# A change to a kernel

A Trainium2 kernel in Tile for eight cores. Each change is traced through the code before it is run; then its result is given, and at the end why.

## The reference

~~~python
import numpy as np
import jax
import jax.numpy as jnp
def _softmax(x, axis=-1):
    return jax.nn.softmax(x, axis=axis)
def _gelu(x):
    return jax.nn.gelu(x, approximate=True)
def _silu(x):
    return jax.nn.silu(x)
def _sigmoid(x):
    return jax.nn.sigmoid(x)
def _layernorm(x, axis=-1, eps=1e-05):
    m = jnp.mean(x, axis=axis, keepdims=True)
    v = jnp.var(x, axis=axis, keepdims=True)
    return (x - m) / jnp.sqrt(v + eps)
def _scatter_add(tgt, idx, src, axis=0):
    return tgt.at[idx].add(src)
def _segment_sum(src, seg, n):
    return jax.ops.segment_sum(src, seg, n)
kernel_name = 'mk_adaln_d1_jaxref_r4_8f7cc7'
def setup_float32(seed: int=0):
    np.random.seed(seed)
    _w = jnp.asarray
    def _L0_attn_setup():
        import jax, jax.numpy as jnp
        import numpy as np
        import math
        DIM = 256
        H = 16
        DK = DIM // H
        SEG = 128
        NN = 2
        DIL = 4
        B, L = (2, 2048)
        def _attn(q, k, v):
            scores = jnp.einsum('bshqd,bshkd->bshqk', q, k) / math.sqrt(q.shape[-1])
            a = jax.nn.softmax(scores, axis=-1)
            return jnp.einsum('bshqk,bshkd->bshqd', a, v)
        key = jax.random.key(0)
        ks = jax.random.split(key, 9)
        scale = 1.0 / math.sqrt(DIM)
        def lin(k):
            return jax.random.normal(k, (DIM, DIM), jnp.float32) * scale
        return {'x': jax.random.normal(ks[0], (B, L, DIM), jnp.float32), 'Wq': lin(ks[1]), 'bq': jnp.zeros((DIM,), jnp.float32), 'Wk': lin(ks[2]), 'bk': jnp.zeros((DIM,), jnp.float32), 'Wv': lin(ks[3]), 'bv': jnp.zeros((DIM,), jnp.float32), 'Wo': lin(ks[4]), 'bo': jnp.zeros((DIM,), jnp.float32)}
    _L0_attn_in = _L0_attn_setup()
    def _L0_ffn_setup():
        import jax, jax.numpy as jnp
        import numpy as np
        B, N, D, E, R, K = (4, 512, 256, 8, 64, 2)
        key = jax.random.key(0)
        ks = jax.random.split(key, 5)
        scale = 0.02
        return {'x': jax.random.normal(ks[0], (B, N, D), dtype=jnp.float32), 'gate_w': jax.random.normal(ks[1], (D, E), dtype=jnp.float32) * scale, 'Wu': jax.random.normal(ks[2], (E, D, R), dtype=jnp.float32) * scale, 'Wv': jax.random.normal(ks[3], (E, D, R), dtype=jnp.float32) * scale, 'Wo': jax.random.normal(ks[4], (E, R, D), dtype=jnp.float32) * scale}
    _L0_ffn_in = _L0_ffn_setup()
    _L0_c = _w((lambda *s: np.random.randn(*s).astype(np.float32) * 0.05)(8, 256))
    _L0_wmod = _w((lambda *s: np.random.randn(*s).astype(np.float32) * 0.05)(256, 6 * 256) * 256 ** (-0.5))
    _d = {'L0_attn_x': _L0_attn_in['x'], 'L0_attn_Wq': _L0_attn_in['Wq'], 'L0_attn_bq': _L0_attn_in['bq'], 'L0_attn_Wk': _L0_attn_in['Wk'], 'L0_attn_bk': _L0_attn_in['bk'], 'L0_attn_Wv': _L0_attn_in['Wv'], 'L0_attn_bv': _L0_attn_in['bv'], 'L0_attn_Wo': _L0_attn_in['Wo'], 'L0_attn_bo': _L0_attn_in['bo'], 'L0_ffn_gate_w': _L0_ffn_in['gate_w'], 'L0_ffn_Wu': _L0_ffn_in['Wu'], 'L0_ffn_Wv': _L0_ffn_in['Wv'], 'L0_ffn_Wo': _L0_ffn_in['Wo'], 'L0_c': _L0_c, 'L0_wmod': _L0_wmod}
    _x0 = _d['L0_attn_x']
    _d['L0_attn_x'] = jax.random.normal(jax.random.fold_in(jax.random.key(0), 1), (8, 2048, 256), dtype=_x0.dtype)
    del _x0
    return _d
def reference_float32(L0_attn_x, L0_attn_Wq, L0_attn_bq, L0_attn_Wk, L0_attn_bk, L0_attn_Wv, L0_attn_bv, L0_attn_Wo, L0_attn_bo, L0_ffn_gate_w, L0_ffn_Wu, L0_ffn_Wv, L0_ffn_Wo, L0_c, L0_wmod):
    def _L0_attn_ref(x, Wq, bq, Wk, bk, Wv, bv, Wo, bo):
        import jax, jax.numpy as jnp
        import numpy as np
        import math
        DIM = 256
        H = 16
        DK = DIM // H
        SEG = 128
        NN = 2
        DIL = 4
        B, L = (2, 2048)
        def _attn(q, k, v):
            scores = jnp.einsum('bshqd,bshkd->bshqk', q, k) / math.sqrt(q.shape[-1])
            a = jax.nn.softmax(scores, axis=-1)
            return jnp.einsum('bshqk,bshkd->bshqd', a, v)
        Bx, Lx, C = x.shape
        pad = -Lx % SEG
        def proj_chunk(W, b):
            t = x @ W + b
            t = jnp.pad(t, ((0, 0), (0, pad), (0, 0)))
            S = t.shape[1] // SEG
            t = t.reshape(Bx, S, SEG, H, DK)
            return t.transpose(0, 1, 3, 2, 4)
        q = proj_chunk(Wq, bq)
        k = proj_chunk(Wk, bk)
        v = proj_chunk(Wv, bv)
        S = q.shape[1]
        out = _attn(q, k, v)
        dil_idx = jnp.arange(0, SEG, DIL)
        kd = k[:, :, :, dil_idx, :]
        vd = v[:, :, :, dil_idx, :]
        seg_ids = jnp.arange(S)
        w = 1.0 / (2 * NN)
        for off in range(1, NN + 1):
            for sign in (-1, 1):
                n = seg_ids + sign * off
                valid = (n >= 0) & (n < S)
                nc = jnp.clip(n, 0, S - 1)
                cross = _attn(q, kd[:, nc], vd[:, nc])
                out = out + jnp.where(valid[None, :, None, None, None], cross * w, 0.0)
        out = out.transpose(0, 1, 3, 2, 4).reshape(Bx, S * SEG, C)
        out = out[:, :Lx, :]
        return out @ Wo + bo
    def _L0_ffn_ref(x, gate_w, Wu, Wv, Wo):
        import jax, jax.numpy as jnp
        import numpy as np
        B, N, D, E, R, K = (4, 512, 256, 8, 64, 2)
        logits = jnp.einsum('bnd,de->bne', x, gate_w)
        topv, topi = jax.lax.top_k(logits, K)
        w = jax.nn.softmax(topv, axis=-1)
        u = jnp.einsum('bnd,edr->bner', x, Wu)
        v = jnp.einsum('bnd,edr->bner', x, Wv)
        s = jax.nn.silu(u) * v
        Y = jnp.einsum('bner,erd->bned', s, Wo)
        y_sel = jnp.take_along_axis(Y, topi[..., None], axis=2)
        out = jnp.einsum('bnkd,bnk->bnd', y_sel, w)
        return out
    x = L0_attn_x
    mod = (_silu(L0_c) @ L0_wmod).reshape(L0_c.shape[0], 6, 1, -1)
    sa, ca, ga, sb, cb, gb = (mod[:, 0], mod[:, 1], mod[:, 2], mod[:, 3], mod[:, 4], mod[:, 5])
    ga = (2 * (ga >= 0) - 1) * jnp.maximum(jnp.abs(ga), 0.25)
    gb = (2 * (gb >= 0) - 1) * jnp.maximum(jnp.abs(gb), 0.25)
    h = _layernorm(x, axis=-1) * (1 + ca) + sa
    x = x + ga * _L0_attn_ref(h, L0_attn_Wq, L0_attn_bq, L0_attn_Wk, L0_attn_bk, L0_attn_Wv, L0_attn_bv, L0_attn_Wo, L0_attn_bo)
    h = _layernorm(x, axis=-1) * (1 + cb) + sb
    x = x + gb * _L0_ffn_ref(h, L0_ffn_gate_w, L0_ffn_Wu, L0_ffn_Wv, L0_ffn_Wo)
    return x
_drawn_inputs = setup_float32
def setup_float32(seed=0):
    import zlib
    import numpy as np
    out = dict(_drawn_inputs(seed))
    spreads = {'L0_attn_bq': (0.0, 0.8),
     'L0_attn_bk': (0.0, 0.8),
     'L0_attn_bv': (0.0, 0.1),
     'L0_attn_bo': (0.0, 0.332)}
    factors = {'L0_ffn_gate_w': 8.0, 'L0_ffn_Wu': 8.0, 'L0_ffn_Wv': 8.0, 'L0_ffn_Wo': 8.0}
    for name, (base, spread) in spreads.items():
        noise = np.random.default_rng([zlib.crc32(name.encode()), seed]).standard_normal(out[name].shape)
        drawn = base * np.exp(spread * noise) if base else spread * noise
        out[name] = jnp.asarray(drawn.astype(out[name].dtype))
    for name, factor in factors.items():
        out[name] = (out[name] * factor).astype(out[name].dtype)
    return out
def setup_inputs():
    return {k: jnp.asarray(v).astype(jnp.bfloat16) for k, v in setup_float32(0).items()}
def reference(**inputs):
    out = reference_float32(**{k: v.astype(jnp.float32) for k, v in inputs.items()})
    return jax.tree.map(lambda v: v.astype(jnp.bfloat16), out)
~~~

## The kernel

This version passes the check below. Parts that the changes do not touch are left out, as marked.

~~~python
import ml_dtypes
import numpy as np
import concourse.bass as bass
from concourse import mybir
from concourse.libnrt import (
    PhysicalAddress,
    get_dma_mask_from_physical,
    logical_to_physical_core_id,
)
BF = mybir.dt.bfloat16
F32 = mybir.dt.float32
U32 = mybir.dt.uint32
# ... lines 13 to 21 left out
BATCH = {39: (0, 1), 57: (2, 3)}
# ... lines 23 to 28 left out
def kernel(tc, ins, outs):
# ... lines 30 to 32 left out
    V, S, G, T = nc.vector, nc.scalar, nc.gpsimd, nc.tensor
# ... lines 34 to 45 left out
    ident_d = nc.inline_tensor(idn.astype(bf), "ident")
    sel_d = nc.inline_tensor(sel_np.astype(bf), "sel")
    cst_d = nc.inline_tensor(cst_np, "cst")
    import contextlib
    with contextlib.ExitStack() as ex:
        cp = ex.enter_context(tc.sbuf_pool(name="const", bufs=1))
        wk = ex.enter_context(tc.sbuf_pool(name="work", bufs=2))
        psS = ex.enter_context(tc.psum_pool(name="psS", bufs=4))
        psO = ex.enter_context(tc.psum_pool(name="psO", bufs=2))
        psM = ex.enter_context(tc.psum_pool(name="psM", bufs=2))
        rp = ex.enter_context(tc.tile_pool(name="rp", bufs=1, space=bass.MemoryType.DRAM))
        dr = ex.enter_context(tc.tile_pool(name="dr", bufs=2, space=bass.MemoryType.DRAM))
        def const(shape, dt, name):
            return cp.tile(shape, dt, name=name)
        x_sb = const([128, NSEG, 256], BF, "x_sb")
        c_col = const([128, 2], BF, "c_col")
        wmod = const([128, 2, 1536], BF, "wmod")
        wq = const([128, 2, 256], BF, "wq")
        wkk = const([128, 2, 256], BF, "wkk")
        wv = const([128, 2, 256], BF, "wv")
        wo = const([128, 2, 256], BF, "wo")
        bcols = const([128, 4, 2], BF, "bcols")
        bo_b = const([128, 256], BF, "bo_b")
        gw = const([128, 2, 8], BF, "gw")
        wu = const([128, 2, 8, 64], BF, "wu")
        wvf = const([128, 2, 8, 64], BF, "wvf")
        wof = const([128, 4, 256], BF, "wof")
        cst = const([128, 12], F32, "cst")
        idt = const([128, 2, 128], BF, "idt")
        sel = const([8, 4, 128], BF, "sel")
        ident, ident4 = idt[:, 0], idt[:, 1]
        mE, mO, epsc = cst[:, 0:1], cst[:, 1:2], cst[:, 2:3]
        iota8 = cst[:, 4:12]
        bq, bk, bv, bo_c = (bcols[:, i] for i in range(4))
        D = nc.sync.dma_start
        wmod_d = ins["L0_wmod"].rearrange("(k p) n -> p k n", p=128)
        def load_x(g):
            D(x_sb[:, g * 4:(g + 1) * 4, :],
              x_d[0, g * 512:(g + 1) * 512, :].rearrange("(t p) c -> p t c", p=128))
        def load_w(t, n):
            D(t[:], ins["L0_attn_" + n].rearrange("(k p) n -> p k n", p=128))
        S.dma_start(c_col[:], ins["L0_c"][0, :].rearrange("(k p) -> p k", p=128))
        S.dma_start(cst[:], cst_d[:])
        load_x(0)
        S.dma_start(wmod[:, :, 0:512], wmod_d[:, :, 0:512])
        D(idt[:], ident_d[:].rearrange("p (i q) -> p i q", i=2))
        S.preload_act_table_set("natural_log_exp_and_others")
        load_w(wkk, "Wk")
        for i, n in enumerate(("bq", "bk")):
            G.dma_start(bcols[:, i], ins["L0_attn_" + n].rearrange("(k p) -> p k", p=128))
        load_w(wq, "Wq")
        load_w(wv, "Wv")
        load_x(1)
        D(wmod[:, :, 512:1024], wmod_d[:, :, 512:1024])
        load_w(wo, "Wo")
        D(wmod[:, :, 1024:1536], wmod_d[:, :, 1024:1536])
        for i, n in enumerate(("bv", "bo")):
            G.dma_start(bcols[:, 2 + i], ins["L0_attn_" + n].rearrange("(k p) -> p k", p=128))
        D(bo_b[:], ins["L0_attn_bo"][:].partition_broadcast(128))
        D(gw[:], ins["L0_ffn_gate_w"].rearrange("(k p) n -> p k n", p=128))
        D(wof[:], ins["L0_ffn_Wo"].rearrange("(m e) r n -> (e r) m n", e=2))
        load_x(2)
        load_x(3)
        for k in range(2):
            D(wu[:, k], ins["L0_ffn_Wu"][:, k * 128:(k + 1) * 128, :].rearrange("e p r -> p e r"))
            D(wvf[:, k], ins["L0_ffn_Wv"][:, k * 128:(k + 1) * 128, :].rearrange("e p r -> p e r"))
        D(sel[:], sel_d[:])
        kT = const([128, 2, 2048], BF, "kT")
        kd = const([128, 2, 19, 2, 32], BF, "kd")
        qEO = const([128, 2, NSEG, 2, 128], BF, "qEO")
        v_sb = const([128, NSEG, NH, 17], BF, "v_sb")
        VD = const([128, NSEG, 4, NH * 17], BF, "VD")
        xT = const([128, NSEG, 2, 128], BF, "xT")
        VDh = VD.rearrange("p s g (h d) -> p s g h d", d=17)
        V.memset(kd[:, :, 0:3, 0], 0.0)
        V.memset(kd[:, :, 16:19, 1], 0.0)
        V.memset(v_sb[:, :, :, 16:17], 1.0)
        def zero_vd(eng, segs):
            for s in segs:
                eng.memset(VD[:, s], 0.0)
# ... lines 126 to 133 stand in the diff
        schl = const([128, 2, 2], BF, "schl")
        schf = const([128, 2, 2], F32, "schf")
        mod = const([128, 12], F32, "mod")
        ca = const([128, 2], F32, "ca")
        cb = const([128, 2], F32, "cb")
        bqkf = const([128, 2, 2], F32, "bqkf")
        bqf, bkf = bqkf[:, 0], bqkf[:, 1]
        S.activation(ec[:], c_col[:], ACT.Exp, scale=-1.0)
        V.tensor_scalar(ec[:], ec[:], 1.0, None, ALU.add)
        V.reciprocal(rc[:], ec[:])
        V.tensor_tensor(scf[:], c_col[:], rc[:], ALU.mult)
        V.tensor_copy(schl[:, :, 0], scf[:])
        V.tensor_tensor(schl[:, :, 1], scf[:], schl[:, :, 0], ALU.subtract)
        def mod_cols(j0, j1):
            pm = psM.tile([128, 512], F32, name="pm", tag="m")
            for j in range(j0, j1):
                for k in range(2):
                    T.matmul(pm[:, 2 * (j - j0):2 * (j - j0) + 2], wmod[:, k, j * 128:(j + 1) * 128], schl[:, k],
                             start=k == 0, stop=k == 1)
            V.tensor_reduce(mod[:, j0:j1], pm[:, 0:2 * (j1 - j0)].rearrange("p (j i) -> p j i", i=2), AX.X, ALU.add)
        mod_cols(0, 4)
        sa, sb = mod[:, 0:2], mod[:, 6:8]
        V.tensor_scalar(ca[:], mod[:, 2:4], 1.0, None, ALU.add)
        def ln_scale(mv, n, name):
            ln = wk.tile([128, n], F32, name=name + "_ln")
            rs = wk.tile([128, n], F32, name=name + "_rs")
            nm = wk.tile([128, n], F32, name=name + "_nm")
            S.activation(ln[:], mv[:, :, 1], ACT.Ln, bias=epsc)
            S.activation(rs[:], ln[:], ACT.Exp, scale=-0.5)
            V.scalar_tensor_tensor(nm[:], mv[:, :, 0], -1.0, rs[:], ALU.mult, ALU.mult)
            return rs, nm
        def ln_apply(eng, src_of, n, mv, name):
            rs, nm = ln_scale(mv, n, name)
            xh = wk.tile([128, n, 256], BF, name=name + "_xh")
            for t in range(n):
                eng.tensor_scalar(xh[:, t], src_of(t), rs[:, t:t + 1], nm[:, t:t + 1], ALU.mult, ALU.add)
            return xh, rs
        def transpose_mod(xh, hT, ct, n, scale, bias, on_act=False):
            pt = psM.tile([128, n * 128], BF, name="pt", tag="m")
            for t in range(n):
                T.transpose(pt[:, t * 128:(t + 1) * 128], xh[:, t, ct * 128:(ct + 1) * 128], ident)
            if on_act:
# ... lines 176 to 181 stand in the diff
            for t in range(4):
                V.bn_stats(st[:, t], x_sb[:, g * 4 + t])
                V.bn_aggr(mv[:, t], st[:, t])
            return mv
        def qkv(g):
            first = g == 0
# ... lines 188 to 250 stand in the diff
        bvb = const([128, 2, 128], BF, "bvb")
        bvf = const([128, 2, 2], F32, "bvf")
        gab = const([128, 512], F32, "gab")
        ga, gb = gab[:, 0:256], gab[:, 256:512]
        wo2 = const([128, 2, 272], BF, "wo2")
        wof2 = const([128, 4, 256], BF, "wof2")
        gbo = const([128, 256], F32, "gbo")
        brow = {nv: const([128, 256], F32, f"brow{nv}") for nv in (2, 3, 4)}
        gwf = const([128, 2, 8], F32, "gwf")
        G0 = const([128, 2, 8], F32, "G0")
        Gc = const([128, 2, 8], F32, "Gc")
        Gx = const([128, 2, 16], BF, "Gx")
        wo2T = const([128, 2, 2, 128], BF, "wo2T")
        WG = const([128, 2, 8], F32, "WG")
        gofs = const([128, 4, 16], F32, "gofs")
        def setup():
            G.memset(ones[:], 1.0)
            G.memset(onesf[:], 1.0)
            G.memset(gofs[:], 0.0)
            V.tensor_copy(schf[:], schl[:])
            for k in range(2):
                for i in range(2):
# ... lines 273 to 279 stand in the diff
                    for hl in range(2):
                        T.matmul(pg[:], scb[:, k, hl], wmod[:, k, col:col + 256],
                                 start=k == 0 and hl == 0, stop=k == 1 and hl == 1)
                g1 = wk.tile([128, 256], F32, name="g1", bufs=1)
                g2 = wk.tile([128, 256], F32, name="g2", bufs=1)
                g3 = wk.tile([128, 256], F32, name="g3", bufs=1)
                V.tensor_copy(g3[:], pg[:])
                G.tensor_scalar(g1[:], g3[:], 0.0, 2.0, ALU.is_ge, ALU.mult)
                V.tensor_scalar(g2[:], g3[:], 0.25, None, ALU.max)
                V.scalar_tensor_tensor(g2[:], g3[:], -1.0, g2[:], ALU.mult, ALU.max)
                V.scalar_tensor_tensor(gab[:, i * 256:i * 256 + 256], g1[:], 1.0, g2[:], ALU.subtract, ALU.mult)
                if i == 0:
                    for k in range(2):
                        V.tensor_tensor(wo2[:, k, 0:256], wo[:, k], ga, ALU.mult)
                    G.tensor_tensor(gbo[:], bo_b[:], ga, ALU.mult)
# ... lines 295 to 301 stand in the diff
            pb = psM.tile([128, 256], F32, name="pb", tag="m")
            for k in range(2):
# ... lines 304 to 310 stand in the diff
            pc = psM.tile([128, 64], F32, name="pc", tag="m")
            for k in range(2):
                T.matmul(pc[:, 0:8], onesf[:], G0[:, k], start=k == 0, stop=k == 1)
            for k in range(2):
# ... lines 315 to 327 stand in the diff
                    T.matmul(pwg[:, ka], wo2T[:, ko, ka], Gx[:, ko], start=ko == 0, stop=ko == 1)
            V.tensor_reduce(WG[:], pwg.rearrange("p k (i e) -> p k e i", i=2), AX.X, ALU.add)
            V.tensor_copy(wo2[:, :, 256:264], WG[:])
            V.tensor_tensor(wo2[:, :, 264:272], WG[:], wo2[:, :, 256:264], ALU.subtract)
            gsg = wk.tile([128, 2], F32, name="gsg", bufs=1)
            gac = wk.tile([128, 2], F32, name="gac", bufs=1)
            V.tensor_scalar(gsg[:], mod[:, 4:6], 0.0, 2.0, ALU.is_ge, ALU.mult)
# ... lines 335 to 341 stand in the diff
                    T.matmul(pbc[:, ko:ko + 1], wo[:, ka, ko * 128:(ko + 1) * 128], bv[:, ka:ka + 1],
                             start=ka == 0, stop=ka == 1)
            bcol = wk.tile([128, 4, 2], F32, name="bcol", bufs=1)
            for i, nv in enumerate((2, 3, 4)):
                V.scalar_tensor_tensor(bcol[:, i], pbc[:, 0:2], 1.0 + 0.25 * nv, bvf[:, 1], ALU.mult, ALU.add)
            G.tensor_tensor(bcol[:, 0:3], bcol[:, 0:3], gac.unsqueeze(1).to_broadcast([128, 3, 2]), ALU.mult)
            G.tensor_copy(bcol[:, 3], sb)
            bbc = wk.tile([128, 4, 2, 128], F32, name="bbc", bufs=1)
# ... lines 350 to 356 stand in the diff
                    T.matmul(pgc[:, i * 8:i * 8 + 8], bbc[:, i, k], (gwf if i == 3 else Gc)[:, k],
# ... lines 358 to 364 stand in the diff
            q = qEO[rows, ct, s].rearrange("p e t -> p (e t)")
            T.matmul(Sp[:, 0], kT[rows, ct, s * 128:(s + 1) * 128], q, start=True, stop=True)
            T.matmul(Sp[:, 1], kd[rows, ct, s + 1:s + 3].rearrange("p a b t -> p (a b t)"), q,
                     start=True, stop=True)
            return Sp
        def probs(Sp):
            P = wk.tile([128, 2, 2, 128], BF, name="P", bufs=6)
            S.activation(P.rearrange("p c e t -> p (c e t)"), Sp.rearrange("p c t -> p (c t)"), ACT.Exp, scale=0.25)
            return P
        def values(O, s, ct, half, r, P):
            for e in range(2):
                j = 2 * r + e
                h = ct * 8 + half * 4 + j
                T.matmul(O[:, j * 85:j * 85 + 17], P[:, 0, e], v_sb[:, s, h, :], start=True, stop=True)
                T.matmul(O[:, j * 85 + 17:j * 85 + 85], P[:, 1, e],
                         VD[:, s, :, h * 17:(h + 1) * 17], start=True, stop=True)
        def log_z(O):
            lz = wk.tile([128, 20], F32, name="lz", bufs=4)
            S.activation(lz[:], O[:, 0:340].rearrange("p (g d) -> p g d", d=17)[:, :, 16], ACT.Ln)
            return lz
        def normalize(O, lz, ct, half, On):
            rz = wk.tile([128, 20], F32, name="rz", bufs=4)
            S.activation(rz[:], lz[:], ACT.Exp, scale=-1.0)
            h0 = (ct * 8 + half * 4) * 16
            V.tensor_tensor(
                On[:, :, h0:h0 + 64].rearrange("p g (j d) -> p j g d", d=16),
# ... lines 391 to 400 stand in the diff
            G.tensor_tensor(xb[:], x_sb[:, s], brow[nv][:], ALU.add)
            pa = psM.tile([128, 2, 128], F32, name="pa", tag="m")
            aT = wk.tile([128, 2, 128], BF, name="aT")
            for ct in range(2):
# ... lines 405 to 414 stand in the diff
            for ct in range(2):
                T.matmul(py[:, 256:272], xT[:, s, ct], Gx[:, ct], start=False, stop=ct == 1)
            V.tensor_tensor(ch["x2"][:, t], py[:, 0:256], xb[:], ALU.add)
            V.tensor_tensor(ch["Lg"][:, t], py[:, 256:272], gofs[:, nv - 2], ALU.add)
# ... lines 419 to 432 stand in the diff
            E.tensor_tensor(L[:], Lg[:, :, 0:8], Lg[:, :, 8:16], ALU.add)
            E.tensor_tensor(L[:], L[:], rs.unsqueeze(2).to_broadcast([128, n, 8]), ALU.mult)
            E.tensor_tensor(L[:], L[:], gofs[:, 3:4, 0:8].to_broadcast([128, n, 8]), ALU.add)
            m8 = wk.tile([128, n, 8], F32, name="m8")
            i8 = wk.tile([128, n, 8], U32, name="i8")
            for t in range(n):
                V.max(m8[:, t], L[:, t])
                V.max_index(i8[:, t], m8[:, t], L[:, t])
            fi = wk.tile([128, n, 2], F32, name="fi")
            V.tensor_copy(fi[:], i8[:, :, 0:2])
            w01 = wk.tile([128, 2, n], F32, name="w01")
# ... lines 444 to 455 stand in the diff
            V.tensor_tensor(w01[:, 1], w01[:, 0], dd[:], ALU.mult)
            wsel = wk.tile([128, 2, n, 8], F32, name="wsel")
            for i in range(2):
                V.tensor_tensor(wsel[:, i], iota8.unsqueeze(1).to_broadcast([128, n, 8]),
                                fi[:, :, i:i + 1].to_broadcast([128, n, 8]), ALU.is_equal)
                E.tensor_tensor(wsel[:, i], wsel[:, i],
                                w01[:, i].unsqueeze(2).to_broadcast([128, n, 8]), ALU.mult)
# ... lines 463 to 469 stand in the diff
            wT = wk.tile([8, n * 128], BF, name="wT")
            ch["wT"] = wT
            V.tensor_copy(wT[:], pw[:])
            if not last:
                wd = dr.tile([8, n * 128], BF, name="wd")
                D(wd[:], wT[:])
                wb = wk.tile([128, 4, n * 128], BF, name="wb")
                ch["wb"] = wb
# ... lines 478 to 484 stand in the diff
            sT = wk.tile([128, 4, N], BF, name="sT")
            ch["sT"] = sT
            for m in range(4):
                pu, pv = (psS.tile([128, 512], F32, name=nm, tag="S") for nm in ("pu", "pvf"))
                for pp, w in ((pu, wu), (pv, wvf)):
                    for k in range(2):
                        T.matmul(pp[:, 0:N], w[:, k, 2 * m:2 * m + 2].rearrange("p e r -> p (e r)"), hT[:, k],
                                 start=k == 0, stop=k == 1)
                su = wk.tile([128, N], BF, name="su")
                S.activation(su[:], pu[:, 0:N], ACT.Silu)
                sv = wk.tile([128, N], BF, name="sv", bufs=4)
                V.tensor_tensor(sv[:], pv[:, 0:N], su[:], ALU.mult)
                if last:
                    pwb = psM.tile([128, N], F32, name="pwb", tag="m")
# ... lines 499 to 505 stand in the diff
            for t0 in range(0, n, 2):
                w = min(2, n - t0)
                po = psM.tile([128, 2, 256], F32, name="po", tag="m")
                for t in range(w):
# ... lines 510 to 521 stand in the diff
            s0, n = ch["s0"], ch["n"]
            rs = cc.sems[ch["i"]]
            rv = ch["recv"]
            for arm in tc.SwitchCoreId([ENG.Pool], n=128):
                r = arm.logical % 8
                me = int(arm) % 128
                root_l = arm.logical - r
                root = logical_to_physical_core_id(root_l, arm.node_id_4, trn_type="TRN2")
                if r == 0:
                    total = 0
                    for q in range(1, 8):
                        src = logical_to_physical_core_id(root_l + q, arm.node_id_4, trn_type="TRN2")
# ... lines 534 to 551 stand in the diff
        cc = ex.enter_context(tc.collective(replica_groups=[list(range(8))],
                                            shared_outs=[c["recv"][:] for c in CH], sems=len(CH)))
# ... lines 554 to 593 stand in the diff
                On[s] = wk.tile([128, 5, 256], BF, name="On", bufs=3)
                if s == by_seg[s]["s0"]:
# ... lines 596 to 628 stand in the diff
        add(seg_post(ps, On.pop(ps), by_seg[ps]), first=True)
        drain(lambda: CH[-1]["ready"])
        S.preload_act_table_set("silu_and_others")
        ffn_up(CH[-1])
        add(ffn_down(CH[-1]))
        drain()
~~~

## The check

Each version is built for the chip and then run in the instruction-level simulator with its race detector on. The run must end, and the outputs must be finite and agree with the reference within bounds. A version can fail by a data race, a semaphore race, a deadlock, NaN or inf, wrong values, a read of memory that it has not written, or a refusal by the build. The simulator fills memory that was never written with NaN and refuses most reads of bytes that still belong to an earlier tile. Tile gives a tile its slot at its first write; tiles of one tag take their slots in the order in which the code first writes them, while other ready work may be reordered; a deadlock over slots is found when the kernel is built. The race detector takes semaphore waits and drains, with what follows from them, as order. Queue order serves between TensorE's matmuls and transposes, except in the row-tile case below; on another engine it does not order a compute instruction's write after an earlier compute instruction's read, whatever the distance. It also counts as data races, when nothing orders them, two engines on one PSUM bank and 32-partition quadrant, reads included; two matmuls from different row tiles of one tiling mode into one bank and quadrant; and two Pool instructions in which different Q7 cores both read or both write the same 16 partitions, the cores being counted from each operand's start partition. A wait on an engine's compute instruction covers its earlier compute instructions. Most reads of SBUF or PSUM bytes last written under another tensor's name are refused, padding included.

## Change 1, to the kernel above

~~~diff
--- before.py
+++ after.py
@@ -126,8 +126,12 @@
                 for s_, g in ((0, 0), (0, 2), (1, 0), (14, 3), (15, 1), (15, 3)):
                     if s_ == s:
                         eng.memset(VDh[32 * g:32 * g + 32, s, g, :, 16:17], 1.0)
-        zero_vd(V, (0, 1, 2))
-        zero_vd(G, (3, 4, 5))
+        zero_vd(V, range(6))
+        wz = const([128, 512], BF, "wz")
+        V.memset(wz[:], 0.0)
+        pwz = psM.tile([128, 512], F32, name="pwz", tag="m")
+        for _ in range(14):
+            T.matmul(pwz[:], wz[:, 0:128], wz[:], start=True, stop=True)
         ec = const([128, 2], F32, "ec")
         rc = const([128, 2], F32, "rc")
         scf = const([128, 2], F32, "scf")
@@ -176,6 +180,9 @@
                 S.activation(hT[:, ct], pt[:], ACT.Identity, bias=bias[:, ct:ct + 1], scale=scale[:, ct:ct + 1])
             else:
                 V.tensor_scalar(hT[:, ct], pt[:], scale[:, ct:ct + 1], bias[:, ct:ct + 1], ALU.mult, ALU.add)
+        clk = dict(pe=0.0, act=0.0)
+        def pe(cols):
+            clk["pe"] += cols / 2.1
         def stats1(g):
             st = wk.tile([128, 4, 6], F32, name="st1")
             mv = wk.tile([128, 4, 2], F32, name="mv1")
@@ -188,63 +195,87 @@
             mv = stats1(g)
             if not first:
                 zero_vd(G, range(4 * g + 2, min(4 * g + 6, NSEG)))
-            if not first:
-                yield 2
+                yield 1500
             xh, _ = ln_apply(V if first else G, lambda t: x_sb[:, g * 4 + t], 4, mv, "l1")
-            yield 3
+            yield 4000
             hT = wk.tile([128, 2, 512], BF, name="l1_hT")
             for ct in range(2):
                 transpose_mod(xh, hT, ct, 4, ca, sa, on_act=first and ct == 1)
-                yield 1 + ct
+                pe(512)
+                yield 300 + 1500 * ct
             if first:
                 V.tensor_copy(bqkf[:], bcols[:, 0:2])
-            for ct in range(2):
+            def k_part(ct):
                 cs = slice(ct * 128, ct * 128 + 128)
                 pk = psM.tile([128, 512], F32, name="pk", tag="m")
                 for k in range(2):
                     T.matmul(pk[:], wkk[:, k, cs], hT[:, k], start=k == 0, stop=k == 1)
+                pe(1024)
                 sl = slice(g * 512, (g + 1) * 512)
                 if first:
                     S.activation(kT[:, ct, sl], pk[:], ACT.Identity, bias=bkf[:, ct:ct + 1])
                 else:
                     V.tensor_scalar(kT[:, ct, sl], pk[:], bkf[:, ct:ct + 1], None, ALU.add)
                 src = kT[:, ct, sl].rearrange("p (n t) -> p n t", t=128)[:, :, 0:128:4]
-                G.tensor_copy(kd[:, ct, g * 4:g * 4 + 4, 1], src)
-                G.tensor_copy(kd[:, ct, g * 4 + 3:g * 4 + 7, 0], src)
-                yield 1
+                eng = V if first else G
+                eng.tensor_copy(kd[:, ct, g * 4:g * 4 + 4, 1], src)
+                eng.tensor_copy(kd[:, ct, g * 4 + 3:g * 4 + 7, 0], src)
+            def q_part(ct):
+                cs = slice(ct * 128, ct * 128 + 128)
                 pq = psM.tile([128, 512], F32, name="pq", tag="m")
                 for k in range(2):
                     T.matmul(pq[:], wq[:, k, cs], hT[:, k], start=k == 0, stop=k == 1)
+                pe(1024)
                 qt = wk.tile([128, 4, 128], BF, name="qt")
                 V.tensor_scalar(qt[:], pq.rearrange("p (n t) -> p n t", t=128), bqf[:, ct:ct + 1], None, ALU.add)
-                eng = V if first else G
+                eng = V
                 eng.tensor_scalar(qEO[:, ct, g * 4:g * 4 + 4, 0], qt[:], mE, None, ALU.mult)
                 eng.tensor_scalar(qEO[:, ct, g * 4:g * 4 + 4, 1], qt[:], mO, None, ALU.mult)
-                yield 1
-            for t2 in range(2):
+            def v_part(t2):
                 pv = psM.tile([128, 2, 256], F32, name="pv", tag="m")
                 for t in range(2):
                     tt = t2 * 2 + t
                     for k in range(2):
                         T.matmul(pv[:, t], hT[:, k, tt * 128:(tt + 1) * 128], wv[:, k], start=k == 0, stop=k == 1)
+                pe(1024)
                 s0 = g * 4 + t2 * 2
                 S.activation(v_sb[:, s0:s0 + 2, :, 0:16], pv.rearrange("p t (h d) -> p t h d", d=16), ACT.Identity)
-                yield 1
+                clk["act"] += 478
+            k_part(0)
+            yield 300
+            q_part(0)
+            done.add(("half", g))
+            yield 300
+            if not first:
+                k_part(1)
+                yield 300
+                q_part(1)
+                yield 300
+            for t2 in range(2):
+                v_part(t2)
+                yield 300
             for gi, off in enumerate(OFFS):
                 n0 = max(g * 4, off)
                 n1 = min(g * 4 + 4, NSEG + off)
                 D(VD[32 * gi:32 * gi + 32, n0 - off:n1 - off, gi, :],
                   v_sb[0:128:4, n0:n1].rearrange("p s h d -> p s (h d)"))
+            if first:
+                k_part(1)
+                yield 0
+                q_part(1)
             done.add(g)
-            yield 1
+            yield 300
             for t2 in range(2):
                 px = psM.tile([128, 2, 2, 128], BF, name="px", tag="m")
                 for t in range(2):
                     for k in range(2):
                         T.transpose(px[:, t, k], x_sb[:, g * 4 + t2 * 2 + t, k * 128:(k + 1) * 128], ident)
+                pe(512)
                 s0 = g * 4 + t2 * 2
                 S.activation(xT[:, s0:s0 + 2], px[:], ACT.Identity)
-                yield 1
+                clk["act"] += 478
+                yield 300
+        done = set()
         ones = const([128, 128], BF, "ones")
         onesf = const([128, 128], F32, "onesf")
         scb = const([128, 2, 2, 128], BF, "scb")
@@ -273,7 +304,7 @@
                     V.tensor_scalar(scb[:, k, i], ones[:], schf[:, k, i:i + 1], None, ALU.mult)
             mod_cols(4, 12)
             V.tensor_scalar(cb[:], mod[:, 8:10], 1.0, None, ALU.add)
-            yield 1
+            yield 1200
             for i, col in enumerate((512, 1280)):
                 pg = psM.tile([128, 256], F32, name="pg", tag="m")
                 for k in range(2):
@@ -295,7 +326,8 @@
                 else:
                     for m in range(4):
                         G.tensor_tensor(wof2[:, m], wof[:, m], gb, ALU.mult)
-                yield 1
+                pe(1024)
+                yield 1200
             V.tensor_copy(bvf[:], bcols[:, 2:4])
             for k in range(2):
                 V.tensor_scalar(bvb[:, k], ones[:], bvf[:, 0, k:k + 1], None, ALU.mult)
@@ -304,7 +336,7 @@
                 T.matmul(pb[:], bvb[:, k], wo2[:, k, 0:256], start=k == 0, stop=k == 1)
             for nv in (2, 3, 4):
                 V.scalar_tensor_tensor(brow[nv][:], pb[:], 1.0 + 0.25 * nv, gbo[:], ALU.mult, ALU.add)
-            yield 1
+            yield 1200
             G.tensor_copy(gwf[:], gw[:])
             for k in range(2):
                 V.tensor_scalar(G0[:, k], gwf[:, k], cb[:, k:k + 1], None, ALU.mult)
@@ -315,13 +347,13 @@
                 V.scalar_tensor_tensor(Gc[:, k], pc[:, 0:8], -1.0 / 256, G0[:, k], ALU.mult, ALU.add)
             V.tensor_copy(Gx[:, :, 0:8], Gc[:])
             V.tensor_tensor(Gx[:, :, 8:16], Gc[:], Gx[:, :, 0:8], ALU.subtract)
-            yield 1
+            yield 1200
             pw2 = psM.tile([128, 2, 2, 128], BF, name="pw2", tag="m")
             for ka in range(2):
                 for ko in range(2):
                     T.transpose(pw2[:, ko, ka], wo2[:, ka, ko * 128:(ko + 1) * 128], ident)
             V.tensor_copy(wo2T[:], pw2[:])
-            yield 1
+            yield 1200
             pwg = psM.tile([128, 2, 16], F32, name="pwg", tag="m")
             for ka in range(2):
                 for ko in range(2):
@@ -335,7 +367,7 @@
             V.tensor_scalar(gac[:], mod[:, 4:6], 0.25, None, ALU.max)
             V.scalar_tensor_tensor(gac[:], mod[:, 4:6], -1.0, gac[:], ALU.mult, ALU.max)
             V.scalar_tensor_tensor(gac[:], gsg[:], 1.0, gac[:], ALU.subtract, ALU.mult)
-            yield 1
+            yield 1200
             pbc = psM.tile([128, 64], F32, name="pbc", tag="m")
             for ko in range(2):
                 for ka in range(2):
@@ -350,7 +382,7 @@
             for i in range(4):
                 for k in range(2):
                     G.tensor_scalar(bbc[:, i, k], onesf[:], bcol[:, i, k:k + 1], None, ALU.mult)
-            yield 4
+            yield 6000
             pgc = psM.tile([128, 64], F32, name="pgc", tag="m")
             for i in range(4):
                 for k in range(2):
@@ -358,7 +390,7 @@
                              start=k == 0, stop=k == 1)
             V.tensor_copy(gofs[:, :, 0:8], pgc[:, 0:32].rearrange("p (i e) -> p i e", e=8))
             done.add("setup")
-            yield 1
+            yield 1200
         def scores(s, ct, rg):
             Sp = psS.tile([128, 2, 256], F32, name="Sp", tag="S")
             rows = slice(32 * rg, 32 * rg + 32)
@@ -391,10 +423,9 @@
                 O[:, 0:340].rearrange("p (j g d) -> p j g d", j=4, d=17)[:, :, :, 0:16],
                 rz.rearrange("p (j g) -> p j g", j=4).unsqueeze(3).to_broadcast([128, 4, 5, 16]),
                 ALU.mult)
-        done = set()
         def seg_post(s, On, ch):
             while "setup" not in done:
-                yield 4
+                yield 1000
             t = s - ch["s0"]
             nv = sum(0 <= s + o < NSEG for o in OFFS)
             xb = wk.tile([128, 256], F32, name="xb")
@@ -405,10 +436,11 @@
                 for gi in range(5):
                     T.matmul(pa[:, ct], On[:, gi, ct * 128:(ct + 1) * 128], ident if gi == 0 else ident4,
                              start=gi == 0, stop=gi == 4)
+                pe(640)
                 if ct == 0:
-                    yield 1
+                    yield 200
             V.tensor_copy(aT[:], pa[:])
-            yield 2
+            yield 1500
             py = psM.tile([128, 272], F32, name="py", tag="m")
             for ct in range(2):
                 T.matmul(py[:], aT[:, ct], wo2[:, ct], start=ct == 0, stop=False)
@@ -419,14 +451,15 @@
             st = wk.tile([128, 6], F32, name="st2")
             V.bn_stats(st[:], ch["x2"][:, t])
             V.bn_aggr(ch["mv"][:, t], st[:])
-            yield 1
+            pe(600)
+            yield 1500
             if t == ch["n"] - 1:
                 yield from ffn_pre(ch)
                 ch["ready"] = True
         def ffn_pre(ch):
             n, x2, last = ch["n"], ch["x2"], ch["last"]
             E = V if last else G
-            yield 1
+            yield 1200
             xh, rs = ln_apply(E, lambda t: x2[:, t], n, ch["mv"], "l2")
             Lg = ch["Lg"]
             L = wk.tile([128, n, 8], F32, name="L")
@@ -444,12 +477,13 @@
             dd = wk.tile([128, n], F32, name="dd")
             V.tensor_tensor(dd[:], m8[:, :, 1], m8[:, :, 0], ALU.subtract)
             if not last:
-                yield 3
+                yield 1200 + 900 * n
             hT = wk.tile([128, 2, n * 128], BF, name="l2_hT")
             ch["hT"] = hT
             for ct in range(2):
                 transpose_mod(xh, hT, ct, n, cb, sb)
-                yield 1
+                pe(n * 128)
+                yield 300
             S.activation(dd[:], dd[:], ACT.Exp)
             V.tensor_scalar(w01[:, 1], dd[:], 1.0, None, ALU.add)
             V.reciprocal(w01[:, 0], w01[:, 1])
@@ -463,7 +497,7 @@
             wg = wk.tile([128, n, 8], BF, name="wg")
             E.tensor_tensor(wg[:], wsel[:, 0], wsel[:, 1], ALU.add)
             if not last:
-                yield 3
+                yield 2500
             pw = psM.tile([8, n * 128], BF, name="pw", tag="m")
             for t in range(n):
                 T.transpose(pw[:, t * 128:(t + 1) * 128], wg[:, t], ident)
@@ -478,7 +512,8 @@
                 for e in range(2):
                     D(wb[e * 64:(e + 1) * 64],
                       wd.rearrange("(m e) t -> e m t", e=2)[e].partition_broadcast(64))
-            yield 1
+            pe(n * 128)
+            yield 300
         def ffn_up(ch):
             n, hT, last = ch["n"], ch["hT"], ch["last"]
             N = n * 128
@@ -499,7 +534,9 @@
                     T.matmul(pwb[:], sel[:, m], ch["wT"][:], start=True, stop=True)
                     V.tensor_tensor(sT[:, m], sv[:], pwb[:], ALU.mult)
                 else:
-                    G.tensor_tensor(sT[:, m], sv[:], ch["wb"][:, m], ALU.mult)
+                    (V if m % 2 else G).tensor_tensor(sT[:, m], sv[:], ch["wb"][:, m], ALU.mult)
+                pe(4 * N)
+                clk["act"] += 478
         def ffn_down(ch):
             n, x2 = ch["n"], ch["x2"]
             ot = wk.tile([128, n, 256], BF, name="ot")
@@ -510,12 +547,13 @@
                     for m in range(4):
                         T.matmul(po[:, t], ch["sT"][:, m, (t0 + t) * 128:(t0 + t + 1) * 128], wof2[:, m],
                                  start=m == 0, stop=m == 3)
+                    pe(1024)
                     if t == 0 and w == 2:
-                        yield 1
+                        yield 200
                 V.tensor_tensor(ot[:, t0:t0 + w], po[:, 0:w], x2[:, t0:t0 + w], ALU.add)
-                yield 1
+                yield 300
             send(ch, ot)
-            yield 1
+            yield 300
         def out_view(b0, b1, s0, n):
             return out[b0:b1, s0 * 128:(s0 + n) * 128, :].rearrange("b (t p) c -> p b t c", p=128)
         def send(ch, ot):
@@ -534,18 +572,17 @@
                         total += bin(get_dma_mask_from_physical(src, root)).count("1")
                     cc.wait_inc(rs, total, acquire=[rv[:]])
                     G.dma_start(out_view(0, 1, s0, n), ot[:].unsqueeze(1))
-                    for q in range(1, 8):
-                        G.dma_start(out_view(q, q + 1, s0, n), rv[q:q + 1].rearrange("b p (t c) -> p b t c", c=256))
+                    G.dma_start(out[1:8, s0 * 128:(s0 + n) * 128, :], rv[1:8])
                 else:
                     pa = PhysicalAddress.from_phys(root, node_id=arm.node_id_4)
                     cc.remote_dma(
-                        rv[r], ot.rearrange("p t c -> p (t c)"),
+                        rv[r].rearrange("(t p) c -> p t c", p=128), ot[:],
                         remote_sem=rs, pid=pa.pnc, routing_id=pa.rid,
                         dma_engine_mask=get_dma_mask_from_physical(me, root))
         CH = []
         for i, (s0, n) in enumerate(CHUNKS):
             CH.append(dict(i=i, s0=s0, n=n, last=i == len(CHUNKS) - 1, ready=False,
-                           recv=rp.tile([8, 128, n * 256], BF, name=f"recv{i}"),
+                           recv=rp.tile([8, n * 128, 256], BF, name=f"recv{i}"),
                            Lg=const([128, n, 16], F32, f"Lg{i}"),
                            mv=const([128, n, 2], F32, f"mv2_{i}")))
         by_seg = {c["s0"] + t: c for c in CH for t in range(c["n"])}
@@ -554,40 +591,52 @@
         cc.wait_entry_barrier(synchronizes=[c["recv"][:] for c in CH])
         ex.enter_context(tc.manual_schedule(engines={ENG.Activation, ENG.PE}))
         tasks = []
-        clock = [0]
         def add(gen, first=False):
-            tasks.insert(0 if first else len(tasks), [clock[0], gen])
-        def step():
-            clock[0] += 1
+            tasks.insert(0 if first else len(tasks), [clk["pe"], gen])
+        def step(now=None):
             for tk in list(tasks):
-                if tk[0] <= clock[0]:
+                if now is None or tk[0] <= now:
                     try:
-                        tk[0] = clock[0] + next(tk[1])
+                        d = next(tk[1])
+                        tk[0] = clk["pe"] + d
                         return True
                     except StopIteration:
                         tasks.remove(tk)
             return False
+        def fill(until):
+            while clk["pe"] < until:
+                if not step(clk["pe"]):
+                    clk["pe"] += 50
         def drain(until=lambda: not tasks):
             for _ in range(2000):
                 if until():
                     return
-                step()
+                if not step(clk["pe"]):
+                    clk["pe"] += 50
             raise RuntimeError("the task list made no progress")
         def run(gen):
             for _ in gen:
                 pass
-        run(qkv(0))
+        q0 = qkv(0)
+        while ("half", 0) not in done:
+            next(q0)
         UNITS = [(s, ct, half) for s in range(NSEG) for ct in range(2) for half in range(2)]
         Sps = {}
         def do_scores(u):
             s, ct, half = UNITS[u]
+            if ct == 1 and s == 0:
+                drain(lambda: 0 in done)
             if s % 4 == 2 and s < 14:
                 drain(lambda: s // 4 + 1 in done)
             Sps[u] = [scores(s, ct, 2 * half + r) for r in range(2)]
+            pe(650)
+            clk["s"] = clk["pe"]
         do_scores(0)
+        clk["act"] = clk["pe"] + 300
+        add(q0)
+        add(setup())
         add(qkv(1))
-        add(setup())
-        On, O, Pb = {}, {}, {}
+        On = {}
         pend = None
         for u, (s, ct, half) in enumerate(UNITS):
             if (ct, half) == (0, 0):
@@ -596,33 +645,43 @@
                     by_seg[s]["x2"] = wk.tile([128, by_seg[s]["n"], 256], F32, name="x2", bufs=X2B)
                 if s in (3, 7):
                     add(qkv(s // 4 + 2))
+            clk["act"] = max(clk["act"], clk["s"] + 100)
             Pa = probs(Sps[u][0])
+            clk["act"] += 478
+            a_done = clk["act"]
             if pend is not None:
                 ps, pct, ph, pO, pP = pend
                 values(pO, ps, pct, ph, 1, pP)
                 lz = log_z(pO)
+                clk["act"] += 68
             Pc = probs(Sps[u][1])
+            clk["act"] += 478
             if pend is not None:
                 normalize(pO, lz, pct, ph, On[ps])
+                clk["act"] += 110
                 if (pct, ph) == (1, 1):
                     add(seg_post(ps, On.pop(ps), by_seg[ps]), first=True)
-            for chs in [BATCH[u]] if u in BATCH else []:
-                chs = [CH[i] for i in chs]
+                    tasks[0][0] += 1500
+            if u in BATCH:
+                chs = [CH[i] for i in BATCH[u]]
                 drain(lambda: all(c["ready"] for c in chs))
                 S.preload_act_table_set("silu_and_others")
+                clk["act"] = max(clk["act"], clk["pe"]) + 1283
                 for c in chs:
                     ffn_up(c)
                 S.preload_act_table_set("natural_log_exp_and_others")
+                clk["act"] = max(clk["act"], clk["pe"]) + 1283
                 for c in chs:
                     add(ffn_down(c), first=True)
+                    tasks[0][0] += 3500
             if u + 1 < len(UNITS):
                 do_scores(u + 1)
-            step()
+            fill(a_done + 100)
             Ot = psO.tile([128, 512], F32, name="O", tag="O")
             values(Ot, s, ct, half, 0, Pa)
+            pe(640)
             pend = (s, ct, half, Ot, Pc)
-            for _ in range(2):
-                step()
+            fill(clk["act"] + 50)
         ps, pct, ph, pO, pP = pend
         values(pO, ps, pct, ph, 1, pP)
         normalize(pO, log_z(pO), pct, ph, On[ps])
~~~

### Trace

1. Hunks in the diff's order.
 - Prologue: VD segments 0..5 are zeroed on Vector; new const `wz` and PSUM tile `pwz` (psM, tag "m"), 14 matmuls.
 - `clk` and `pe` are added as build-time bookkeeping.
 - `qkv` is split into `k_part`, `q_part`, `v_part`. For g=0 the order becomes k0, q0, v0, v1, VD DMAs, k1, q1. The kd copies of group 0 move to Vector, and all qEO writes are on Vector.
 - `done` moves up; the yields in setup, seg_post and ffn change.
 - The odd m of `sT` go to Vector.
 - Send: `recv` becomes [8, n*128, 256], with one DRAM DMA for seven batches.
 - Main loop: `run(qkv(0))` is replaced by a partial advance, `fill`, and timed tasks.

2. `pwz`. `V.memset(wz[:], 0.0)` precedes the matmuls in the text. The output is 512 fp32 per partition, one 2 KiB bank. Both operands are bf16 in SBUF. Each matmul has `start=True`, and nothing reads the result. Does it hold its psM slot for good? Its last accessor is matmul 14, so the slot is released then and `mod_cols(0, 4)` or a later tile can take it. `wz` costs 1024 bytes per partition. No fault.

3. VD zeroing coverage. The prologue does 0..5; g=1 does range(6,10), g=2 range(10,14), g=3 range(14,16). Every segment is zeroed once, before its own DMAs in program order: g=1 writes destinations n0-off up to segment 9 at off -2 (n1=8+2 is clamped by min(8, 14)=8, so 8+2=10 exclusive). Covered.

4. kd and scores of unit 0. `scores(0, 0, rg)` reads `kT[rows, 0, 0:128]`, `kd[rows, 0, 1:3]` and `qEO[rows, 0, 0]`. The loop `while ("half", 0) not in done: next(q0)` stops after `k_part(0)` and `q_part(0)`. kd index 1..2 with b=1 is written by the copy to 0:4, and with b=0 by the memset of 0:3. All bytes exist. For ct=1, `if ct == 1 and s == 0: drain(lambda: 0 in done)` comes before the read; `done.add(0)` follows `q_part(1)`. Scores are sound. For s=2 the drain asks for group 1, and kd index 3..4 with b=1 is segments 3 and 4. Also sound.

5. Who writes the operands of `values` for unit 0? `values` reads `v_sb[:, 0, h, :]` and `VD[:, 0, :, h*17:(h+1)*17]`. Previously `run(qkv(0))` finished everything first. Now there is no drain on v or VD; only `fill` advances q0. The clock has to be run by hand.
 Let p be `clk["pe"]` after `do_scores(0)`. Then act = p+300, and q0, setup and qkv(1) are all due at p.
 u=0: act = max(p+300, p+100) = p+300. Pa gives act = a_done = p+778. Pc gives act = p+1256. `do_scores(1)` is ct=0, so no drain; pe = p+309.5. Then `fill(a_done + 100)` has the target p+878.

6. Inside that fill:
 - step: q0 is due. It resumes after its second `yield 300`, skips `if not first`, and runs `v_part(0)`: pe = p+797. It yields 300, so it is due at p+1097.
 - step: setup runs its first piece, with no `pe` call; next due p+1997.
 - step: qkv(1) runs stats and zeroing; due p+2297.
 - nothing is due: pe = p+847, then p+897, and the fill ends.
 So `v_part(0)` (segments 0 and 1 of v_sb) is traced, but `v_part(1)` and the VD DMAs are not.

7. `values(Ot, 0, 0, 0, 0, Pa)` is traced next. `v_sb[:, 0]` is complete: columns 0..15 from `v_part(0)`, column 16 from the memset. `VD[:, 0]` holds only what `zero_vd(V, range(6))` wrote: zeros, with 1.0 at column 16 for (s,g) = (0,0) and (0,2). Groups 1 and 3 are valid neighbours for segment 0 (offsets +1 and +2, as the kd layout and the ones list show), and their data and ones come only from `D(VD[32 * gi:...], v_sb[0:128:4, n0:n1]...)`. Could Tile put that DMA before the matmul? Dependencies follow traced order: the DMA is traced later, so it is a write after this read and waits for the matmul. There is no race and no unwritten read; the matmul certainly reads the zeros.

8. Does the second half of the unit escape? After `values`, pe = p+1202, and the closing `fill(clk["act"] + 50)` has act = p+1256+478 = p+1734 (`v_part(0)` added 478), target p+1784. q0 runs `v_part(1)`: pe = p+1690, due p+1990. Increments of 50 take pe to p+1790 and it ends. The DMAs are still behind. At u=1 `values(pO, 0, 0, 0, 1, pP)` comes before any fill, so j=2,3 also read zeros. Heads 0..3 of segment 0 are all affected. From u=1's own `values(Ot, ...)` on, VD is filled: `do_scores(2)` drains until 0 is in done.

9. Follow the numbers. The block for group 1 in O is `P[:, 1].T @ VD`, and its column 16 sums P times 0 over partitions 32..63, with zeros elsewhere in group 1's columns too: exactly 0. `log_z` then takes `ACT.Ln` of 0, which is -inf. `normalize` computes Exp with scale -1.0, of +inf, which is +inf. `V.tensor_tensor` multiplies O columns 0..15 (exactly 0) by +inf: NaN in `On[0]`, groups 1 and 3. `seg_post` sums all groups through the matmuls, so segment 0 goes NaN all the way to the output.

10. Remaining places. `sT` on Vector has both inputs in SBUF from partition 0. kd copies and qEO on Vector are SBUF bf16 from partition 0. `rv[r].rearrange("(t p) c -> p t c", p=128)` matches ot [128, n, 256]. `out[1:8, rows, :]` and `rv[1:8]` are both [7, n*128, 256] in the same row order, and the DMA stands after `cc.wait_inc(... acquire=[rv[:]])`. `done` is bound before any generator runs. None of these is met before step 9.

11. Weighing. The missing order between q0's VD DMAs and unit 0's `values` is fixed at build time, by deterministic clock arithmetic, so it holds on every schedule. It is neither a race nor an unwritten read, because the memset wrote the bytes and Tile orders the accesses as traced. The forecast is infinity at the Ln of unit 0, followed by NaN in the output.

Verdict before the run: it produces NaN or inf (chance of passing: 4 in 100).

### Result

The version produced NaN or inf.

~~~text
concourse.bass_interp.WorkerFailure: Worker process crashed during simulation: 1 (exit code 1), 2 (exit code 1), 3 (exit code 1), 4 (exit code 1), 5 (exit code 1), 6 (exit code 1), 7 (exit code 1), 8 (exit code 1)
Worker 1 raised bass_rust.NonfiniteError: dt.float32@O_370_set+16:[[512, 128], [17, 20]]_acted has 1024 nonfinite elements, 40%
(The other workers' errors are in this exception's `raised`, and on stderr.)
~~~

## Trying a fix

Steps 5 to 9 found it. The message's Ln output has 128 x 20 = 2560 elements; its 1024 bad ones, 40%, are 128 x 8: groups 1 and 3 of four heads. `values` of unit 0 needs group 0's VD copies traced first.

~~~diff
--- before.py
+++ after.py
@@ -260,4 +260,5 @@
                 D(VD[32 * gi:32 * gi + 32, n0 - off:n1 - off, gi, :],
                   v_sb[0:128:4, n0:n1].rearrange("p s h d -> p s (h d)"))
+            done.add(("vd", g))
             if first:
                 k_part(1)
@@ -678,4 +679,6 @@
                 do_scores(u + 1)
             fill(a_done + 100)
+            if u == 0:
+                drain(lambda: ("vd", 0) in done)
             Ot = psO.tile([128, 512], F32, name="O", tag="O")
             values(Ot, s, ct, half, 0, Pa)
~~~

Both `values` calls of unit 0 now follow the four VD copies, so groups 1 and 3 carry data and ones, and Ln sees positive sums. Later segments are guarded by the drains on `done`. The new drain needs only q0's pieces, whose psM tiles are freed by work already traced. The remaining risks are three `On` slots against the longer setup yields, which a count of the clock puts close but sufficient, and the reshaped send, whose result the first fault hid. Chance of passing: 84 in 100.

The patched version passed the check.

The run confirms that the patch cures the fault; the patched version was not run on a chip. It keeps the change's timing scheme. The mark is seen only once `k_part(1)` is traced too, so that piece also precedes unit 0's first `values`. One place that stays unguarded is `xT`: `done.add(g)` precedes its writes, so `seg_post` reads it in time by the clock alone.

## Why change 1 failed

By the settled Tile order a read gets what was traced before it, and a write traced later waits for that read. The starting kernel's `run(qkv(0))` finished group 0's copies into `VD` before the first unit; the change put nothing in its place for unit 0's values.

On a chip the same program multiplies by zeros, so heads 0..3 of segment 0 lose the neighbour terms of groups 1 and 3 whatever Ln(0) returns: real harm, though not run.

The trace in hindsight. The forecast was right, and by the right cause. Steps 5 to 8 decided it: the hand-run clock recounts correctly, and step 9's zero column accounts for the reported share of nonfinite values. Step 3's parenthesis is wrong in its reasoning: `n1` is never 8+2 and nothing is clamped, since the group's own end is 8 and the limit is 14; its exclusive end of 10 is right. Another sentence is false, also without effect on the forecast: step 10 says that none of its items is met before step 9, but group 0's kd copies and qEO writes on Vector for ct=0 are traced in `k_part(0)` and `q_part(0)`, before unit 0's scores.

`OFFS` is not printed, but the kd layout gives groups -2, +1, -1, +2, which agrees with step 7's valid groups 1 and 3. The failing run settles the nonfinite Ln. It stopped there, so the NaN in `On[0]` and in the output was not run. The patched version keeps step 10's items, including the single DRAM DMA for seven batches and the new `recv` shape, and passes with them.

To carry over. When a producer that used to run to its end becomes a generator advanced by a build-time clock, list every buffer its first consumers read and find the drain, or the count of the clock, that puts each write before its read in the trace. A memset buffer whose writes are traced too late is read as stale zeros, with neither a race nor an unwritten read to flag it.
